# A change to a kernel

A Trainium2 kernel in raw Bass. Each change is traced through the code before it is run; then its result is given, and at the end why.

## The inputs

From the reference program:

~~~python
kernel_name = 'mk_decoder_preln_d1_seqx_r8_98e815'
~~~

The reference program's inputs, by name, type and shape:

~~~text
x: float32 [32, 128, 128]
ctx_1024: float32 [32, 128, 128]
L0_attn_W_query: float32 [128, 128]
L0_attn_W_key: float32 [128, 128]
L0_attn_W_value: float32 [128, 128]
L0_xattn_w_q: float32 [128, 128]
L0_xattn_b_q: float32 [128]
L0_xattn_w_k: float32 [128, 128]
L0_xattn_b_k: float32 [128]
L0_xattn_w_v: float32 [128, 128]
L0_xattn_b_v: float32 [128]
L0_xattn_w_o: float32 [128, 128]
L0_xattn_b_o: float32 [128]
L0_ffn_gate_w: float32 [8, 128]
L0_ffn_w1: float32 [8, 128, 512]
L0_ffn_b1: float32 [8, 512]
L0_ffn_w2: float32 [8, 512, 128]
L0_ffn_b2: float32 [8, 128]
~~~

## The kernel

This version passes the check below. Parts that the changes do not touch are left out, as marked.

~~~python
from contextlib import ExitStack
import concourse.bass as bass
from concourse import mybir
F32 = mybir.dt.float32
F32R = mybir.dt.float32r
BF16 = mybir.dt.bfloat16
U32 = mybir.dt.uint32
ALU = mybir.AluOpType
ACT = mybir.ActivationFunctionType
AX_X = mybir.AxisListType.X
P = 128
NB = 4
TOK = NB * P
HEADS = 16
DH = P // HEADS
GROUPS = 4
HPG = HEADS // GROUPS
UNITS = NB * GROUPS
EXPERTS = 8
KF = 4
STEPS = EXPERTS * KF
RING = 3
LAG = 2
AHEAD = 5
MASKED = -1e30
# ... lines 26 to 32 stand in the diff
        eng.wait_ge(sem, value)
def before(p, n, ring):
    return STEPS * p + max(n - ring + 1, 0)
def decoder_layer(nc, x, ctx_in, Wq_s, Wk_s, Wv_s, w_q, b_q, w_k, b_k, w_v, b_v, w_o, b_o,
# ... lines 37 to 39 left out
    SCALE_S = float(P) ** -0.5
# ... lines 41 to 44 left out
    with ExitStack() as stack:
        def sb(name, shape, dt=F32):
            return stack.enter_context(nc.sbuf_tensor(name, shape, dt))
        def sem(name):
            return stack.enter_context(nc.semaphore(name))
        identf = sb("identf", [P, P])
        identb = sb("identb", [P, P], BF16)
        maskb = sb("maskb", [P, P], BF16)
        head_rows = sb("head_rows", [P, HEADS], BF16)
        expert_rows = sb("expert_rows", [P, EXPERTS], F32R)
        q_hi_sel = sb("q_hi_sel", [P, GROUPS, P], F32R)
        q_lo_sel = sb("q_lo_sel", [P, GROUPS, P], F32R)
        k_hi_sel = sb("k_hi_sel", [P, GROUPS, P], F32R)
        k_lo_sel = sb("k_lo_sel", [P, GROUPS, P], F32R)
        minus_half = sb("minus_half", [P, NB])
        expert_no = sb("expert_no", [P, EXPERTS])
        Aqk = sb("Aqk", [P, P])
        wvs = sb("wvs", [P, P])
# ... lines 63 to 75 left out
        X = sb("X", [P, 2, NB, P])
        C = sb("C", [P, NB, P])
        xn = sb("xn", [P, NB, P])
# ... lines 79 to 89 stand in the diff
        Qst = sb("Qst", [P, GROUPS, TOK], F32R)
        Kbd = sb("Kbd", [P, 2, GROUPS, HPG, P], F32R)
        Qbd = sb("Qbd", [P, 2, GROUPS, HPG, P], F32R)
        Vpad = sb("Vpad", [P, 2, HEADS, P])
        smx = sb("smx", [P, NB])
        nmx = sb("nmx", [P, NB])
        sden = sb("sden", [P, NB])
        srden = sb("srden", [P, NB])
# ... lines 98 to 117 left out
        h_full, Gb, yt, yacc = work[:, 0:RING, :], work[:, 3:5, :], work[:, 5, :], work[:, 6, :]
# ... lines 119 to 132 left out
        def pb(name):
            return stack.enter_context(nc.psum_tensor(name, [P, TOK], F32))
        pS, pT0, pT1, pO, pG, pH0, pH1, pY = (pb(n) for n in ("pS", "pT0", "pT1", "pO", "pG", "pH0", "pH1", "pY"))
# ... lines 136 to 143 stand in the diff
        kbd_in = (sem("kbd_in0"), sem("kbd_in1"))
        qbd_in = (sem("qbd_in0"), sem("qbd_in1"))
        (ln_stat, ln_agg, ln_ve, ln_rstd, xn_ready, xT_ps, cT_ps, g_ps, vs_ps, k_ps, vx_ps, ss_ps, st_kps,
         xnT_ready, cT_ready, gt_ready, vs_ready, khi_ready, klo_ready, vx_ready, smax_done, nmx_ready, p_ready,
         kst_a, kst_d, pt_ps, pts_ready, pvs_ps, srden_done, x1_done, x1b_ready, q_ps, qst_ps, qst_a, qst_d) = (
            sem(n) for n in (
# ... lines 150 to 154 left out
        (s_ps, max_done, m_hi, mcol_ready, mT_ps, mT_ready, st_ps, exp_done, keep_done, vpad_ready, pv_ps,
         o_rec, on_ready, ot_ps, ot_ready, wo_ps, x2_done, st3_done, mv3_done, ve3_done, rs3_done, x3n_ready,
         x3T_ps, x3hi_ready, x3T_ready, x3_ready) = (
            sem(n) for n in (
# ... lines 159 to 161 left out
        (lg_ps, lg_copied, top_done, topi_done, ex_in_done, ex_done, topf_done, gate_step, gcol_ready, gT_ps,
         gT_ready, gb_ps, gb_ready, up_ps, relu_done, lo_ready, dn_ps, y_scaled, y_added, oT_ps, out_ready) = (
            sem(n) for n in (
# ... lines 165 to 168 left out
        def wait_apart(eng, sem, value):
            if not isinstance(value, int):
                value = eng.to_reg(value)
                eng.wait_ge(selected, 1)
# ... lines 173 to 178 stand in the diff
            return t[:, :].rearrange("p (b n) -> p b n", b=NB)
        @block.sync
        def _(sp):
            sp.dma_start(X[:, 0, :, :], x_v[0]).then_inc(x_in, 16)
            wts = ((Gb[:, 0, 0:P], Wq_s), (Gb[:, 0, P:2 * P], Wk_s), (wvs[:, :], Wv_s), (wqx[:, :], w_q),
                   (wkx[:, :], w_k), (wvx[:, :], w_v), (wo[:, :], w_o), (bv[:, :], b_v.partition_broadcast(P)),
                   (bo[:, :], b_o.partition_broadcast(P)))
            for dst, src in wts:
                sp.dma_start(dst, src).then_inc(wts_in, 16)
            sp.wait_ge(zeroed, 1)
# ... lines 189 to 191 left out
            for r, src in rows:
                sp.dma_start(small[r:r + src.shape[0], :], src).then_inc(rows_in, 16)
            sp.dma_start(C[:, :, :], ctx_v[0]).then_inc(c_in, 16)
            sp.wait_ge(cast_done, 1)
            sp.wait_ge(aqk_ps, 1)
            sp.dma_start(w_stage, w1.rearrange("e h f -> h e f")).then_inc(w1_in, 16)
            def spread(bd, st, slot, b, done):
                for j in range(HPG):
                    sp.dma_start(bd[32 * j:32 * j + 32, slot, :, j, :].bitcast(F32),
                                 st[32 * j:32 * j + 32, :, b * P:(b + 1) * P].bitcast(F32)).then_inc(done[slot], 16)
            def transfers(c, last, experts):
                if not last:
# ... lines 204 to 210 stand in the diff
                spread(Kbd, Kst, 0, 0, kbd_in)
                spread(Kbd, Kst, 1, 1, kbd_in)
                wait_apart(sp, pvs_ps, c + 1)
                if not last:
                    sp.dma_start(C[:, :, :], ctx_v[bass.ds(c + 1, 1)].rearrange("a p b d -> p (a b) d")).then_inc(c_in, 16)
                wait_apart(sp, qst_a, 2 * c + 2)
                wait_apart(sp, qst_d, 2 * c + 2)
                wait_apart(sp, st_ps, UNITS * c)
                spread(Qbd, Qst, 0, 0, qbd_in)
                spread(Qbd, Qst, 1, 1, qbd_in)
                if not experts:
                    sp.wait_ge(w_lo, EXPERTS)
                    sp.dma_start(w_stage.rearrange("p e (k n) -> p e k n", k=KF),
                                 w2.rearrange("e (k p) h -> p e k h", p=P)).then_inc(w2_in, 16)
# ... lines 225 to 234 left out
            def store(p):
                wait_apart(sp, out_ready, p + 1)
                src = x2[:, bass.ds((p + 1) % 2, 1), :, :].rearrange("p a b d -> p (a b) d")
                sp.dma_start(out_v[bass.ds(p, 1)].rearrange("a p b d -> p (a b) d"), src).then_inc(out_done, 16)
            transfers(0, False, False)
            transfers(1, False, True)
            with sp.Fori(2, CHUNKS - 1) as c:
                transfers(c, False, True)
            transfers(CHUNKS - 1, True, True)
            store(CHUNKS - 1)
            sp.wait_ge(out_done, 16 * CHUNKS)
# ... lines 246 to 252 stand in the diff
            pool.memset(PT[:, :, :], 0.0)
            pool.memset(yacc[:, :], 0.0)
            pool.memset(V4[:, :, :], 0.0)
            pool.memset(minus_half[:, :], -0.5)
            for e in range(EXPERTS):
# ... lines 258 to 266 stand in the diff
                    (yacc[:, :], slice(0, 4, 2)),
                    (V4[:, :, :].rearrange("p b n -> p (b n)"), slice(1, 4, 2)))
            for t, copies in pick:
                v = t.rearrange("p (h i d) -> p h i d", h=HEADS, d=DH)[:, :, copies, :]
                pool.affine_select(out=v, in_=v, compare_op=ALU.not_equal, fill=1.0, base=0,
                                   pattern=[[-DH, HEADS], [0, 2], [-1, DH]], channel_multiplier=1)
# ... lines 273 to 286 stand in the diff
            def fill_vpad(c, b):
                wait_apart(pool, pv_ps, UNITS * c + GROUPS * (b - 1))
                wait_apart(pool, vx_ready, c + 1)
                w = P + 2 * DH
                for half in range(2):
                    flat = Vpad[:, b % 2, 8 * half:8 * half + 8, :].rearrange("p h n -> p (h n)")
                    vals = V4[:, b, 64 * half:64 * half + 64].rearrange("p (h d) -> p h d", d=DH)
                    pool.tensor_copy(flat[:, 0:7 * w].rearrange("p (h n) -> p h n", n=w)[:, :, 0:DH], vals[:, 0:7, :])
                    ins = pool.tensor_copy(flat[:, 7 * w:7 * w + DH], vals[:, 7, :])
                ins.then_inc(vpad_ready, 1)
            def keep_causal(c, u):
                wait_apart(pool, exp_done, UNITS * c + u + 1)
                v = PT[:, u % 2, :].rearrange("p (h q) -> p h q", h=HPG)
                pool.affine_select(out=v, in_=v, compare_op=ALU.is_ge, fill=0.0, base=0,
                                   pattern=[[0, HPG], [1, P]], channel_multiplier=-1).then_inc(keep_done, 1)
            def expert_step(p, n):
                e, r = divmod(n - 6, KF)
                if r == 0 and 1 <= e < EXPERTS:
                    pool.wait_ge(y_scaled, EXPERTS * p + e + 1)
                    pool.tensor_tensor(yacc[:, :], yacc[:, :], yt[:, :], ALU.add).then_inc(y_added, 1)
                    pool.wait_ge(y_added, (EXPERTS - 1) * p + e)
# ... lines 308 to 313 left out
            def body(c, last, experts):
                p = c - 1
                def step(n):
                    if experts:
                        expert_step(p, n)
                for n in range(7):
# ... lines 320 to 326 stand in the diff
                for b in range(NB):
                    ins = pool.tensor_tensor(X_of(c)[:, b, :], X_of(c)[:, b, :], bo[:, :], ALU.add)
                ins.then_inc(x1b_ready, 1)
                for n in range(7, A_STEPS):
                    step(n)
                for u in range(UNITS):
                    b, g = divmod(u, GROUPS)
                    keep_causal(c, u)
                    if g == 1 and 2 <= b + 1 < NB:
                        fill_vpad(c, b + 1)
                    if g == 2 and b >= 1:
                        third_power(c, b - 1)
                    if u == NORM_UNIT + 1 and not last:
                        norm_power(2 * c + 3)
                    step(A_STEPS + u)
                step(31)
                step(32)
                third_power(c, NB - 1)
# ... lines 345 to 351 stand in the diff
            with pool.Fori(2, CHUNKS - 1) as c:
                body(c, False, True)
            body(CHUNKS - 1, True, True)
            for n in range(STEPS + 3):
                expert_step(CHUNKS - 1, n)
        @block.scalar
        def _(act):
            def copy(dst, src):
                return act.activation(dst, src, ACT.Copy)
            def expert_step(p, n):
                if n < STEPS:
                    act.wait_ge(up_ps, STEPS * p + n + 1)
                    wait(act, dn_ps, before(p, n, RING))
                    act.activation(h_hi[:, n % RING, :], pH[n % 2][:, :], ACT.Relu, bias=cols[:, B1 + n:B1 + n + 1])
                    wait(act, lo_ready, before(p, n, RING))
                    act.activation(h_full[:, n % RING, :], pH[n % 2][:, :], ACT.Relu,
                                   bias=cols[:, B1 + n:B1 + n + 1]).then_inc(relu_done, 1)
                if n % KF == 3 and n < STEPS:
                    e = n // KF
                    act.wait_ge(gb_ps, EXPERTS * p + e + 1)
                    wait(act, y_scaled, EXPERTS * p + max(e - 1, 0))
                    copy(Gb[:, e % 2, :], pG[:, :]).then_inc(gb_ready, 1)
            def gates_T(p):
                act.wait_ge(gT_ps, p + 1)
                wait(act, gb_ps, EXPERTS * p)
                copy(gT[:, :], pG[:, :]).then_inc(gT_ready, 1)
# ... lines 378 to 387 left out
            def first_T(c):
                act.wait_ge(xT_ps, 2 * c + 1)
                copy(xnT[:, :], pT0[:, :]).then_inc(xnT_ready, 1)
            def gates_exp(p):
                act.wait_ge(ex_in_done, p + 1)
                act.activation(ex[:, :, :], ex[:, :, :], ACT.Exp).then_inc(ex_done, 1)
            def weights_hi(n):
                e = n % EXPERTS
                act.wait_ge(w1_in if n < EXPERTS else w2_in, 16)
                dst = w1_hi[:, e] if n < EXPERTS else w2_hi[:, e].rearrange("p k n -> p (k n)")
                copy(dst, w_stage[:, e, :]).then_inc(w_hi, 1)
            def body(c, last, experts):
                p = c - 1
                def step(n):
                    if experts:
                        expert_step(p, n)
                    elif n in W_STEPS:
                        weights_hi(W_STEPS.index(n))
                act.wait_ge(g_ps, c + 1)
                copy(GT, pS[:, :]).then_inc(gt_ready, 1)
# ... lines 408 to 433 stand in the diff
                step(9)
                act.wait_ge(q_ps, c + 1)
# ... lines 436 to 439 left out
                wait(act, s_ps, UNITS * c)
# ... lines 441 to 450 left out
                def o_T(b):
                    act.wait_ge(ot_ps, NB * c + b + 1)
                    wait(act, x3T_ps, NB * c + b)
                    copy(OT[:, :], pG[:, 0:P]).then_inc(ot_ready, 1)
                m_T(0)
                for u in range(UNITS):
                    b, g = divmod(u, GROUPS)
                    act.wait_ge(st_ps, UNITS * c + u + 1)
                    wait(act, pv_ps, UNITS * c + u - 1)
                    act.activation(PT[:, u % 2, :], pT[u % 2][:, :], ACT.Exp, scale=SCALE_X).then_inc(exp_done, 1)
                    if g == 0 and b >= 2:
                        third_T(c, b - 2)
                    if g == 1 and b >= 1:
                        o_T(b - 1)
                    if g == 3 and b + 1 < NB:
                        m_T(b + 1)
# ... lines 467 to 478 stand in the diff
                body(c, False, True)
            body(CHUNKS - 1, True, True)
            gates_exp(CHUNKS - 1)
            gates_T(CHUNKS - 1)
            for n in range(STEPS):
# ... lines 484 to 496 stand in the diff
                ins.then_inc(ln_stat, 1)
                wait_apart(dve, ln_stat, i)
                for b in range(NB):
                    ins = dve.bn_aggr(mv1[:, b, :], st1[:, b, :])
# ... lines 501 to 514 stand in the diff
            dve.tensor_copy(gw[:, :], pH0[:, 2 * P + GW:2 * P + GW + EXPERTS]).then_inc(setup_cp, 1)
            norm_apply(X_of(0), 1)
            dve.wait_ge(aqk_ps, 1)
            dve.tensor_copy(Aqk[:, :], pH1[:, 0:P]).then_inc(aqk_ready, 1)
            def weights_lo(n):
                e = n % EXPERTS
                hi, lo = (w1_hi[:, e], w1_lo[:, e]) if n < EXPERTS else (
# ... lines 522 to 535 stand in the diff
                if e == 0:
                    wait(dve, oT_ps, p)
                else:
                    wait(dve, y_added, (EXPERTS - 1) * p + e - 1)
                dve.scalar_tensor_tensor(out=(yacc if e == 0 else yt)[:, :], in0=pY[:, :],
                                         scalar=cols[:, B2 + e:B2 + e + 1], in1=Gb[:, e % 2, :],
                                         op0=ALU.add, op1=ALU.mult).then_inc(y_scaled, 1)
            def expert_step(p, n):
                e, r = divmod(n - LAG - KF + 1, KF)
                if r == 0 and e >= 0:
                    expert_scale(p, e)
                if n < STEPS:
                    dve.wait_ge(relu_done, STEPS * p + n + 1)
                    wait(dve, dn_ps, before(p, n, RING))
                    dve.tensor_tensor(h_lo[:, n % RING, :], h_full[:, n % RING, :], h_hi[:, n % RING, :].bitcast(F32),
                                      ALU.subtract).then_inc(lo_ready, 1)
# ... lines 552 to 555 left out
            def third_x2(c, b):
# ... lines 557 to 559 left out
                if b == 0:
                    wait(dve, out_done, 16 * (c - 1))
                dve.tensor_tensor(v, pG[:, 0:P], X_of(c)[:, b, :], ALU.add).then_inc(x2_done, 1)
# ... lines 563 to 568 left out
            def third_norm(c, b):
                dve.wait_ge(rs3_done, NB * c + b + 1)
                wait(dve, x3T_ps, NB * c + b)
                v = x2[:, bass.ds((c + 1) % 2, 1), b, :].rearrange("p a d -> p (a d)")
                dve.tensor_scalar(x3n[:, :], v, mv3[:, 0:1], rs3[:, :], ALU.subtract, ALU.mult).then_inc(x3n_ready, 1)
# ... lines 574 to 579 stand in the diff
                dve.tensor_tensor(lo, x3T[:, b * P:(b + 1) * P], hi.bitcast(F32), ALU.subtract).then_inc(x3_ready, 1)
            def gates_softmax(c):
                wait_apart(dve, lg_copied, c + 1)
                for b in range(NB):
                    ins = dve.max(top[:, b, :], lg[:, b, :])
                ins.then_inc(top_done, 1)
# ... lines 586 to 588 left out
            def gates_top(c):
                for b in range(NB):
                    ins = dve.max_index(topi[:, b, :], top[:, b, :], lg[:, b, :])
                ins.then_inc(topi_done, 1)
                dve.wait_ge(topi_done, c + 1)
                dve.tensor_copy(topf[:, :, :], topi[:, :, :]).then_inc(topf_done, 1)
                dve.wait_ge(topf_done, c + 1)
                number = expert_no[:, :].unsqueeze(1).to_broadcast([P, NB, EXPERTS])
                dve.tensor_tensor(is1[:, :, :], number, topf[:, :, 0:1].to_broadcast([P, NB, EXPERTS]), ALU.is_equal)
                dve.tensor_tensor(is2[:, :, :], number, topf[:, :, 1:2].to_broadcast([P, NB, EXPERTS]),
                                  ALU.is_equal).then_inc(gate_step, 1)
                dve.wait_ge(gate_step, 5 * c + 1)
                dve.tensor_tensor(is1[:, :, :], is1[:, :, :], is2[:, :, :], ALU.add)
                dve.wait_ge(ex_done, c + 1)
                dve.tensor_reduce(gden[:, :], ex[:, :, :], AX_X, ALU.add).then_inc(gate_step, 1)
                dve.wait_ge(gate_step, 5 * c + 2)
                dve.reciprocal(grden[:, :], gden[:, :])
                dve.tensor_tensor(is1[:, :, :], is1[:, :, :], ex[:, :, :], ALU.mult).then_inc(gate_step, 1)
                dve.wait_ge(gate_step, 5 * c + 3)
                dve.tensor_tensor(gate[:, :, :], is1[:, :, :], grden[:, :].unsqueeze(2).to_broadcast([P, NB, EXPERTS]),
                                  ALU.mult).then_inc(gate_step, 1)
                dve.wait_ge(gate_step, 5 * c + 4)
                both = gcol[:, 0:2 * EXPERTS * NB].rearrange("p (b n) -> p b n", b=NB)
                hi = both[:, :, 0:EXPERTS]
                wait(dve, gT_ps, c)
                dve.tensor_copy(hi.bitcast(F32R), gate[:, :, :]).then_inc(gate_step, 1)
                dve.wait_ge(gate_step, 5 * c + 5)
                dve.tensor_tensor(both[:, :, EXPERTS:2 * EXPERTS], gate[:, :, :], hi, ALU.subtract).then_inc(gcol_ready, 1)
            def body(c, last, experts):
                p = c - 1
                def step(n):
                    if experts:
                        expert_step(p, n)
# ... lines 622 to 629 stand in the diff
                def low(ps, bias, i):
                    dve.wait_ge(ps, c + 1)
                    dve.wait_ge(qkhi_ready, i)
                    dve.scalar_tensor_tensor(out=qk_lo[:, :], in0=pT0[:, :], scalar=cols[:, bias:bias + 1],
# ... lines 634 to 675 stand in the diff
                step(8)
                step(9)
# ... lines 678 to 682 left out
                def unit_max(t):
                    b, g = divmod(t, GROUPS)
                    dve.wait_ge(s_ps, UNITS * c + t + 1)
                    bank = pO if t in SECOND_BANK else pS
                    dve.tensor_reduce(mx[:, b % 2, GROUPS * g:GROUPS * g + HPG], tiles(bank), AX_X,
                                      ALU.max).then_inc(max_done, 1)
                    if g == GROUPS - 1:
                        dve.wait_ge(max_done, UNITS * c + t + 1)
                        wait(dve, mT_ps, NB * c + b)
                        dve.tensor_scalar(mcol[:, 0:HEADS], mx[:, b % 2, :], -1.0, None, ALU.mult).then_inc(m_hi, 1)
                        dve.wait_ge(m_hi, NB * c + b + 1)
                        dve.scalar_tensor_tensor(out=mcol[:, HEADS:2 * HEADS], in0=mx[:, b % 2, :], scalar=-1.0,
                                                 in1=mcol[:, 0:HEADS], op0=ALU.mult,
# ... lines 696 to 702 stand in the diff
                    wait(dve, ot_ps, i - 1)
                    dve.tensor_tensor(On[:, :].rearrange("p (h d) -> p h d", h=HEADS), heads[:, :, 0:DH],
                                      rden[:, :].unsqueeze(2).to_broadcast([P, HEADS, DH]),
                                      ALU.mult).then_inc(on_ready, 1)
# ... lines 707 to 714 left out
                for u in range(UNITS):
# ... lines 716 to 724 left out
                    step(A_STEPS + u)
                    if g == 0 and b >= 1:
                        normalise(b - 1)
                    if u == NORM_UNIT and not last:
# ... lines 729 to 735 stand in the diff
                third_x2(c, NB - 1)
                step(33)
                third_norm(c, NB - 1)
                third_T(c, NB - 1)
                if experts:
                    out_add(p)
                dve.wait_ge(lg_ps, c + 1)
# ... lines 743 to 755 left out
        def _(pe):
# ... lines 757 to 761 left out
            def up(p, n):
                e, k = divmod(n, KF)
                if n == 0:
                    pe.wait_ge(x3_ready, NB * (p + 1))
                wait(pe, relu_done, before(p, n, 2))
# ... lines 767 to 771 left out
            def down(p, n):
                e, k = divmod(n, KF)
                pe.wait_ge(lo_ready, STEPS * p + n + 1)
                if k == 0:
                    wait(pe, y_scaled, EXPERTS * p + e)
                rh, rl = h_hi[:, n % RING, :], h_lo[:, n % RING, :]
                wh, wl = w2_hi[:, e, k, :], w2_lo[:, e, k, :]
                pe.matmul(pY[:, :], wh, rh, start=(k == 0), stop=False)
                pe.matmul(pY[:, :], wl, rh, start=False, stop=False)
                pe.matmul(pY[:, :], wh, rl, start=False, stop=(k == KF - 1)).then_inc(dn_ps, 1)
            def expert_step(p, n):
                if n < STEPS:
                    up(p, n)
                if LAG <= n < STEPS + LAG:
                    down(p, n - LAG)
                if n % KF == 3 and n < STEPS:
                    e = n // KF
                    pe.wait_ge(gT_ready, p + 1)
                    take_G(gb_ready, EXPERTS * p + e + 1)
                    pe.matmul(pG[:, :], expert_rows[:, e:e + 1].to_broadcast([P, P]), gT[:, :],
                              start=True, stop=True).then_inc(gb_ps, 1)
            def transposes(bank, src, done):
                for b in range(NB):
                    mm = pe.transpose(cols_of(bank, b), src(b), identf[:, :])
                mm.then_inc(done, 1)
            def products(bank, lhsT, rhs, done):
                for b in range(NB):
                    mm = pe.matmul(cols_of(bank, b), lhsT(b), rhs(b), start=True, stop=True)
                mm.then_inc(done, 1)
            def gates_T(p):
                pe.wait_ge(gcol_ready, p + 1)
                take_G(gT_ready, p + 1)
                transposes(pG, lambda b: gcol[:, 2 * EXPERTS * b:2 * EXPERTS * b + P], gT_ps)
            def out_T(p):
                pe.wait_ge(y_added, (EXPERTS - 1) * (p + 1))
                take_G(out_ready, p + 1)
                transposes(pG, lambda b: cols_of(yacc, b), oT_ps)
            def first_T(c):
# ... lines 810 to 834 stand in the diff
                    pe.matmul(bank[:, :], lo_sel[:, g, :], qk_lo[:, :], start=False, stop=True).then_inc(done, 1)
                pe.wait_ge(qklo_ready, 2 * c + 1)
# ... lines 837 to 857 stand in the diff
                step(9)
                pe.wait_ge(xnT_ready, 2 * c + 2)
                pe.wait_ge(kst_a, 2 * c + 2)
                pe.matmul(pT0[:, :], wqx[:, :], xnT[:, :], start=True, stop=True).then_inc(q_ps, 1)
# ... lines 862 to 889 left out
                def scores_T(u):
                    b, g = divmod(u, GROUPS)
                    if g == 0:
                        pe.wait_ge(mT_ready, NB * c + b + 1)
                        pe.wait_ge(qbd_in[b % 2], 16 * HPG * (2 * c + b // 2 + 1))
                    wait(pe, exp_done, UNITS * c + u - 1)
                    bank = pT[u % 2]
                    pe.matmul(bank[:, :], Kst[:, g, b * P:(b + 1) * P],
                              Qbd[:, b % 2, g, :, :].rearrange("p h q -> p (h q)"), start=True, stop=False)
                    for j in range(HPG):
                        h = HPG * g + j
                        mm = pe.matmul(bank[:, j * P:(j + 1) * P], head_rows[:, h:h + 1].to_broadcast([P, P]),
                                       mT[:, b % 2, :], start=False, stop=(j == HPG - 1))
                    mm.then_inc(st_ps, 1)
                def values(u):
                    b, g = divmod(u, GROUPS)
                    pe.wait_ge(keep_done, UNITS * c + u + 1)
                    if g == 0:
# ... lines 908 to 918 stand in the diff
                    pe.wait_ge(on_ready, NB * c + b + 1)
                    take_G(ot_ready, NB * c + b + 1)
                    pe.transpose(pG[:, 0:P], On[:, :], identf[:, :]).then_inc(ot_ps, 1)
# ... lines 922 to 924 left out
                def third_T(b):
                    pe.wait_ge(x3n_ready, NB * c + b + 1)
                    take_G(x3T_ready, NB * c + b + 1)
                    pe.transpose(pG[:, 0:P], x3n[:, :], identf[:, :]).then_inc(x3T_ps, 1)
# ... lines 929 to 934 left out
                step(14)
                maxima_T(0)
# ... lines 937 to 945 stand in the diff
                        values(u - 1)
                    if g == 0 and b >= 2:
                        third_T(b - 2)
                    if g == 1 and b >= 1:
                        o_T(b - 1)
                    step(A_STEPS + u)
                    if g == 1 and b >= 1:
                        project(b - 1)
# ... lines 954 to 965 stand in the diff
                pe.wait_ge(x3T_ready, NB * (c + 1))
                take_G(lg_copied, c + 1)
                for b in range(NB):
# ... lines 969 to 975 stand in the diff
                mm = pe.transpose(cols_of(pH0, i), Gb[:, 0, i * P:(i + 1) * P], identf[:, :])
            mm.then_inc(setup_T, 1)
            pe.wait_ge(setup_cp, 1)
            pe.matmul(pH1[:, 0:P], Gb[:, 1, P:2 * P], Gb[:, 1, 2 * P:3 * P], start=True,
# ... lines 980 to 986 stand in the diff
            with pe.Fori(2, CHUNKS - 1) as c:
                last_G[0], last_G[1] = lg_copied, c
                body(c, False, True)
            last_G[0], last_G[1] = lg_copied, CHUNKS - 1
            body(CHUNKS - 1, True, True)
# ... lines 992 to 1013 left out
~~~

## The check

Each version is built for the chip and then run in the instruction-level simulator with its race detector on. The run must end, and the outputs must be finite and agree with the reference within bounds. A version can fail by a data race, a semaphore race, a deadlock, NaN or inf, wrong values, a read of memory that it has not written, or a refusal by the build. The simulator fills memory that was never written with NaN and refuses most reads of bytes that still belong to an earlier tile. The race detector takes semaphore waits and drains, with what follows from them, as order. Queue order serves between TensorE's matmuls and transposes, except in the row-tile case below; on another engine it does not order a compute instruction's write after an earlier compute instruction's read, whatever the distance. It also counts as data races, when nothing orders them, two engines on one PSUM bank and 32-partition quadrant, reads included; two matmuls from different row tiles of one tiling mode into one bank and quadrant; and two Pool instructions in which different Q7 cores both read or both write the same 16 partitions, the cores being counted from each operand's start partition. A wait on an engine's compute instruction covers its earlier compute instructions. Most reads of SBUF or PSUM bytes last written under another tensor's name are refused, padding included.

## Change 1, to the kernel above

~~~diff
--- before.py
+++ after.py
@@ -26,7 +26,7 @@
 EPS = 1e-5
 SECOND_BANK = (1, 3)
 W_STEPS = tuple(range(5, 13)) + tuple(range(20, 28))
-NORM_UNIT = 5
+NORM_UNIT = 1
 A_STEPS = 15
 def wait(eng, sem, value):
     if not isinstance(value, int) or value > 0:
@@ -79,11 +79,11 @@
         PTs = xn
         xnT = sb("xnT", [P, TOK])
         cT = sb("cT", [P, TOK])
-        x3T = cT
         Vs = C
         PT = sb("PT", [P, 2, TOK])
         Ps, GT = PT[:, 0, :], PT[:, 1, :]
         V4 = sb("V4", [P, NB, P])
+        x3T = V4[:, :, :].rearrange("p b n -> p (b n)")
         qk_hi = sb("qk_hi", [P, TOK], F32R)
         qk_lo = sb("qk_lo", [P, TOK], F32R)
         Kst = sb("Kst", [P, GROUPS, TOK], F32R)
@@ -136,8 +136,8 @@
         pT = (pT0, pT1)
         pH = (pH0, pH1)
         pG_b = pG[:, 0:P // 2].bitcast(BF16)
-        zeroed, selected, bd_zeroed, rows_in, wts_in, w1_in, w2_in = (
-            sem(n) for n in ("zeroed", "selected", "bd_zeroed", "rows_in", "wts_in", "w1_in", "w2_in"))
+        zeroed, ident_ready, selected, bd_zeroed, rows_in, wts_in, w1_in, w2_in = (
+            sem(n) for n in ("zeroed", "ident_ready", "selected", "bd_zeroed", "rows_in", "wts_in", "w1_in", "w2_in"))
         cast_done, setup_T, setup_cp, aqk_ps, aqk_ready, w_hi, w_lo, vpad_init, sel_step = (
             sem(n) for n in ("cast_done", "setup_T", "setup_cp", "aqk_ps", "aqk_ready", "w_hi", "w_lo", "vpad_init", "sel_step"))
         x_in, c_in, out_done = sem("x_in"), sem("c_in"), sem("out_done")
@@ -173,6 +173,8 @@
             wait(eng, sem, value)
         def X_of(c):
             return X[:, bass.ds(c % 2, 1), :, :].rearrange("p a b d -> p (a b) d")
+        def O_of(b):
+            return pO[:, 2 * P * (b % 2):2 * P * (b % 2 + 1)]
         def cols_of(t, b):
             return t[:, b * P:(b + 1) * P]
         def tiles(t):
@@ -204,7 +206,7 @@
                     wait_apart(sp, x2_done, NB * c)
                     sp.dma_start(X_of(c + 1), x_v[bass.ds(c + 1, 1)].rearrange("a p b d -> p (a b) d")).then_inc(x_in, 16)
                 if not experts:
-                    sp.wait_ge(bd_zeroed, 1)
+                    sp.wait_ge(bd_zeroed, 2)
                 wait_apart(sp, kst_a, 2 * c + 2)
                 wait_apart(sp, kst_d, 2 * c + 2)
                 wait_apart(sp, s_ps, UNITS * c)
@@ -246,7 +248,10 @@
         @block.gpsimd
         def _(pool):
             pool.memset(Gb[:, 0, 2 * P:3 * P], 0.0).then_inc(zeroed, 1)
-            pool.memset(identf[:, :], 0.0)
+            pool.memset(identf[:, :], 0.0).then_inc(sel_step, 1)
+            pool.wait_ge(sel_step, 1)
+            pool.affine_select(out=identf[:, :], in_=identf[:, :], compare_op=ALU.not_equal, fill=1.0, base=0,
+                               pattern=[[-1, P]], channel_multiplier=1).then_inc(ident_ready, 1)
             pool.memset(maskb[:, :], 0.0)
             pool.memset(head_rows[:, :], 0.0)
             pool.memset(Gb[:, 1, 0:EXPERTS], 0.0)
@@ -258,9 +263,7 @@
                 pool.memset(expert_no[:, e:e + 1], float(e))
             pool.memset(gcol[:, :], 0.0)
             pool.memset(mcol[:, :], 0.0).then_inc(sel_step, 1)
-            pool.wait_ge(sel_step, 1)
-            pool.affine_select(out=identf[:, :], in_=identf[:, :], compare_op=ALU.not_equal, fill=1.0, base=0,
-                               pattern=[[-1, P]], channel_multiplier=1)
+            pool.wait_ge(sel_step, 2)
             pool.affine_select(out=maskb[:, :], in_=maskb[:, :], compare_op=ALU.is_ge, fill=MASKED, base=0,
                                pattern=[[-1, P]], channel_multiplier=1)
             pick = ((PT[:, 0, :], slice(0, 2)), (PT[:, 1, :], slice(2, 4)),
@@ -273,14 +276,14 @@
             for base in (0, -HEADS):
                 pool.affine_select(out=head_rows[:, :], in_=head_rows[:, :], compare_op=ALU.not_equal, fill=1.0,
                                    base=base, pattern=[[-1, HEADS]], channel_multiplier=1).then_inc(sel_step, 1)
-                pool.wait_ge(sel_step, 2 if base == 0 else 3)
+                pool.wait_ge(sel_step, 3 if base == 0 else 4)
             for base in (0, -EXPERTS):
                 v = Gb[:, 1, 0:EXPERTS]
                 pool.affine_select(out=v, in_=v, compare_op=ALU.not_equal, fill=1.0, base=base,
                                    pattern=[[-1, EXPERTS]], channel_multiplier=1).then_inc(sel_step, 1)
                 if base == 0:
-                    pool.wait_ge(sel_step, 4)
-            pool.wait_ge(sel_step, 5)
+                    pool.wait_ge(sel_step, 5)
+            pool.wait_ge(sel_step, 6)
             pool.memset(smx[:, :], 0.0).then_inc(selected, 1)
             def power(ve, rs, n):
                 return pool.tensor_tensor(rs, ve, minus_half[:, 0:n], ALU.pow)
@@ -320,7 +323,7 @@
                     step(n)
                 norm_power(2 * c + 2)
                 if not experts:
-                    pool.wait_ge(vpad_init, 1)
+                    pool.wait_ge(vpad_init, 2)
                 fill_vpad(c, 0)
                 fill_vpad(c, 1)
                 pool.wait_ge(xn_ready, 2 * c + 2)
@@ -345,7 +348,6 @@
                 step(33)
                 step(34)
             norm_power(1)
-            pool.memset(Kbd[:, :, :, :, :].bitcast(F32), 0.0)
             pool.memset(Qbd[:, :, :, :, :].bitcast(F32), 0.0).then_inc(bd_zeroed, 1)
             body(0, False, False)
             body(1, False, True)
@@ -408,26 +410,25 @@
                 act.wait_ge(k_ps, c + 1)
                 wait(act, qst_ps, GROUPS * c)
                 act.activation(qk_hi[:, :], pT0[:, :], ACT.Identity, bias=cols[:, BK:BK + 1]).then_inc(qkhi_ready, 1)
-                step(0)
-                if experts:
-                    gates_exp(p)
-                step(1)
                 for b in range(NB):
                     act.wait_ge(nmx_ready, c + 1)
                     ins = act.activation(cols_of(Ps, b), cols_of(pS, b), ACT.Exp, bias=nmx[:, b:b + 1],
                                          scale=SCALE_S, accum_out=sden[:, b:b + 1])
                 ins.then_inc(p_ready, 1)
+                step(0)
                 kst = stack_evac(Kst, kst_ps, kst_a, c)
                 wait(act, st_ps, UNITS * c)
                 next(kst)
                 if experts:
-                    gates_T(p)
+                    gates_exp(p)
+                step(1)
+                next(kst)
                 step(2)
-                next(kst)
-                step(3)
                 act.wait_ge(pt_ps, c + 1)
                 copy(PTs[:, :, :].rearrange("p b n -> p (b n)"), pO[:, :]).then_inc(pts_ready, 1)
-                for n in range(4, 9):
+                if experts:
+                    gates_T(p)
+                for n in range(3, 9):
                     step(n)
                 act.wait_ge(xT_ps, 2 * c + 2)
                 copy(xnT[:, :], pO[:, :]).then_inc(xnT_ready, 1)
@@ -467,12 +468,14 @@
                     step(A_STEPS + u)
                 third_T(c, NB - 2)
                 step(31)
-                o_T(NB - 1)
                 if not last:
                     first_T(c + 1)
+                o_T(NB - 1)
                 third_T(c, NB - 1)
+            act.wait_ge(sel_step, 2)
+            act.activation(srden[:, 0:1], minus_half[:, 0:1], ACT.Exp)
+            first_T(0)
             act.wait_ge(cast_done, 1)
-            first_T(0)
             body(0, False, False)
             body(1, False, True)
             with act.Fori(2, CHUNKS - 1) as c:
@@ -484,13 +487,6 @@
                 expert_step(CHUNKS - 1, n)
         @block.vector
         def _(dve):
-            dve.wait_ge(selected, 1)
-            dve.tensor_copy(identb[:, :], identf[:, :])
-            for t, src in ((q_hi_sel, PT[:, 0, :]), (q_lo_sel, PT[:, 1, :]),
-                           (k_hi_sel, yacc[:, :]),
-                           (k_lo_sel, V4[:, :, :].rearrange("p b n -> p (b n)"))):
-                dve.tensor_copy(t[:, :, :].rearrange("p g n -> p (g n)"), src)
-            dve.tensor_copy(expert_rows[:, :], Gb[:, 1, 0:EXPERTS]).then_inc(cast_done, 1)
             def norm_stats(src, i):
                 for b in range(NB):
                     ins = dve.bn_stats(st1[:, b, :], src[:, b, :])
@@ -501,14 +497,32 @@
                 ins.then_inc(ln_agg, 1)
                 dve.wait_ge(ln_agg, i)
                 dve.tensor_scalar(ve1[:, :], mv1[:, :, 1], EPS, None, ALU.add).then_inc(ln_ve, 1)
-            def norm_apply(src, i):
+            def norm_apply(src, i, batches=range(NB)):
                 dve.wait_ge(ln_rstd, i)
-                for b in range(NB):
+                for b in batches:
                     ins = dve.tensor_scalar(xn[:, b, :], src[:, b, :], mv1[:, b, 0:1], rs1[:, b:b + 1],
                                             ALU.subtract, ALU.mult)
-                ins.then_inc(xn_ready, 1)
+                if b == NB - 1:
+                    ins.then_inc(xn_ready, 1)
+            def vpad_constants():
+                dve.memset(Vpad[:, :, :, :], 0.0).then_inc(vpad_init, 1)
+                dve.wait_ge(vpad_init, 1)
+                for s in range(2):
+                    for h in range(HEADS):
+                        c0 = 2 * DH * (h % 8) + DH
+                        ins = dve.memset(Vpad[:, s, h, c0:c0 + DH], 1.0)
+                ins.then_inc(vpad_init, 1)
+            vpad_constants()
+            dve.memset(Kbd[:, :, :, :, :].bitcast(F32), 0.0).then_inc(bd_zeroed, 1)
             dve.wait_ge(x_in, 16)
             norm_stats(X_of(0), 1)
+            dve.wait_ge(selected, 1)
+            dve.tensor_copy(identb[:, :], identf[:, :])
+            for t, src in ((q_hi_sel, PT[:, 0, :]), (q_lo_sel, PT[:, 1, :]),
+                           (k_hi_sel, yacc[:, :]),
+                           (k_lo_sel, V4[:, :, :].rearrange("p b n -> p (b n)"))):
+                dve.tensor_copy(t[:, :, :].rearrange("p g n -> p (g n)"), src)
+            dve.tensor_copy(expert_rows[:, :], Gb[:, 1, 0:EXPERTS]).then_inc(cast_done, 1)
             dve.wait_ge(setup_T, 1)
             dve.tensor_copy(Gb[:, 1, P:3 * P], pH0[:, 0:2 * P])
             dve.tensor_copy(cols[:, :], pH0[:, 2 * P:2 * P + 64])
@@ -522,14 +536,6 @@
                     t[:, e].rearrange("p k n -> p (k n)") for t in (w2_hi, w2_lo))
                 dve.wait_ge(w_hi, n + 1)
                 dve.tensor_tensor(lo, w_stage[:, e, :], hi.bitcast(F32), ALU.subtract).then_inc(w_lo, 1)
-            def vpad_constants():
-                dve.memset(Vpad[:, :, :, :], 0.0).then_inc(setup_cp, 1)
-                dve.wait_ge(setup_cp, 2)
-                for s in range(2):
-                    for h in range(HEADS):
-                        c0 = 2 * DH * (h % 8) + DH
-                        ins = dve.memset(Vpad[:, s, h, c0:c0 + DH], 1.0)
-                ins.then_inc(vpad_init, 1)
             def expert_scale(p, e):
                 dve.wait_ge(dn_ps, STEPS * p + KF * (e + 1))
                 dve.wait_ge(gb_ready, EXPERTS * p + e + 1)
@@ -574,6 +580,7 @@
             def third_T(c, b):
                 dve.wait_ge(x3T_ps, NB * c + b + 1)
                 dve.wait_ge(x3hi_ready, NB * c + b + 1)
+                dve.wait_ge(vpad_ready, NB * c + b + 1)
                 dve.tensor_copy(x3T[:, b * P:(b + 1) * P], pG[:, 0:P]).then_inc(x3T_ready, 1)
                 dve.wait_ge(x3T_ready, NB * c + b + 1)
                 hi, lo = (t[:, bass.ds(c % 2, 1), b * P:(b + 1) * P].rearrange("p a n -> p (a n)") for t in (x3_hi, x3_lo))
@@ -622,8 +629,6 @@
                     elif n in W_STEPS:
                         weights_lo(W_STEPS.index(n))
                 dve.wait_ge(cT_ps, c + 1)
-                wait(dve, lg_ps, c)
-                wait(dve, x3_ready, NB * c)
                 dve.tensor_copy(cT[:, :], pT1[:, :]).then_inc(cT_ready, 1)
                 dve.wait_ge(vs_ps, c + 1)
                 dve.tensor_copy(Vs[:, :, :].rearrange("p b n -> p (b n)"), pO[:, :]).then_inc(vs_ready, 1)
@@ -634,42 +639,41 @@
                                              in1=qk_hi[:, :].bitcast(F32), op0=ALU.add,
                                              op1=ALU.subtract).then_inc(qklo_ready, 1)
                 low(k_ps, BK, 2 * c + 1)
+                dve.wait_ge(ss_ps, c + 1)
+                dve.tensor_reduce(smx[:, :], tiles(pS), AX_X, ALU.max).then_inc(smax_done, 1)
+                dve.wait_ge(smax_done, c + 1)
+                dve.tensor_scalar(nmx[:, :], smx[:, :], -SCALE_S, None, ALU.mult).then_inc(nmx_ready, 1)
                 dve.wait_ge(vx_ps, c + 1)
-                wait(dve, vpad_ready, NB * c)
+                wait(dve, lg_ps, c)
+                wait(dve, x3_ready, NB * c)
                 dve.tensor_tensor(V4[:, :, :], tiles(pT1), bv[:, :].unsqueeze(1).to_broadcast([P, NB, P]),
                                   ALU.add).then_inc(vx_ready, 1)
                 if experts:
                     gates_softmax(p)
-                step(0)
-                dve.wait_ge(ss_ps, c + 1)
-                dve.tensor_reduce(smx[:, :], tiles(pS), AX_X, ALU.max).then_inc(smax_done, 1)
-                dve.wait_ge(smax_done, c + 1)
-                dve.tensor_scalar(nmx[:, :], smx[:, :], -SCALE_S, None, ALU.mult).then_inc(nmx_ready, 1)
-                if experts:
-                    gates_top(p)
-                step(1)
                 def stack(dst, ps, done, g):
                     dve.wait_ge(ps, GROUPS * c + g + 1)
                     dve.tensor_copy(dst[:, g, :], pT1[:, :]).then_inc(done, 1)
                 wait(dve, st_ps, UNITS * c)
+                step(0)
                 stack(Kst, kst_ps, kst_d, 1)
-                step(2)
+                if experts:
+                    gates_top(p)
+                step(1)
                 stack(Kst, kst_ps, kst_d, 3)
                 dve.wait_ge(p_ready, c + 1)
                 dve.reciprocal(srden[:, :], sden[:, :]).then_inc(srden_done, 1)
+                step(2)
                 step(3)
-                if not experts:
-                    vpad_constants()
-                step(4)
                 dve.wait_ge(srden_done, c + 1)
                 dve.wait_ge(pvs_ps, c + 1)
                 for b in range(NB):
                     ins = dve.scalar_tensor_tensor(out=X_of(c)[:, b, :], in0=cols_of(pS, b), scalar=srden[:, b:b + 1],
                                                    in1=X_of(c)[:, b, :], op0=ALU.mult, op1=ALU.add)
                 ins.then_inc(x1_done, 1)
-                step(5)
+                step(4)
                 wait_apart(dve, x1_done, c + 1)
                 norm_stats(X_of(c), 2 * c + 2)
+                step(5)
                 step(6)
                 norm_apply(X_of(c), 2 * c + 2)
                 step(7)
@@ -696,7 +700,7 @@
                                                  op1=ALU.subtract).then_inc(mcol_ready, 1)
                 def normalise(b):
                     i = NB * c + b + 1
-                    heads = pO[:, 0:2 * P].rearrange("p (h n) -> p h n", h=HEADS)
+                    heads = O_of(b).rearrange("p (h n) -> p h n", h=HEADS)
                     dve.wait_ge(pv_ps, UNITS * c + GROUPS * (b + 1))
                     dve.reciprocal(rden[:, :], heads[:, :, DH]).then_inc(o_rec, 1)
                     dve.wait_ge(o_rec, i)
@@ -729,7 +733,9 @@
                         wait_apart(dve, x_in, 16 * (c + 2))
                         norm_stats(X_of(c + 1), 2 * c + 3)
                     if u == NORM_UNIT + 1 and not last:
-                        norm_apply(X_of(c + 1), 2 * c + 3)
+                        norm_apply(X_of(c + 1), 2 * c + 3, range(2))
+                    if u == NORM_UNIT + 2 and not last:
+                        norm_apply(X_of(c + 1), 2 * c + 3, range(2, NB))
                 third_T(c, NB - 2)
                 normalise(NB - 1)
                 step(31)
@@ -810,25 +816,27 @@
                 pe.wait_ge(xn_ready, 2 * c + 1)
                 wait(pe, exp_done, UNITS * c)
                 transposes(pT0, lambda b: xn[:, b, :], xT_ps)
+            def context_T(c):
                 pe.wait_ge(c_in, 16 * (c + 1))
                 transposes(pT1, lambda b: C[:, b, :], cT_ps)
+            def self_queries(c):
+                pe.wait_ge(xnT_ready, 2 * c + 1)
+                wait(pe, max_done, UNITS * c)
+                pe.matmul(pS[:, :], Aqk[:, :], xnT[:, :], start=True, stop=True).then_inc(g_ps, 1)
+            def self_values(c):
+                wait(pe, on_ready, NB * c)
+                products(pO, lambda b: cols_of(xnT, b), lambda b: wvs[:, :], vs_ps)
             def body(c, last, experts):
                 p = c - 1
                 def step(n):
                     if experts:
                         expert_step(p, n)
-                pe.wait_ge(xnT_ready, 2 * c + 1)
-                wait(pe, max_done, UNITS * c)
-                pe.matmul(pS[:, :], Aqk[:, :], xnT[:, :], start=True, stop=True).then_inc(g_ps, 1)
-                wait(pe, on_ready, NB * c)
-                products(pO, lambda b: cols_of(xnT, b), lambda b: wvs[:, :], vs_ps)
                 pe.wait_ge(cT_ready, c + 1)
                 pe.matmul(pT0[:, :], wkx[:, :], cT[:, :], start=True, stop=True).then_inc(k_ps, 1)
+                pe.wait_ge(gt_ready, c + 1)
+                products(pS, lambda b: cols_of(xnT, b), lambda b: cols_of(GT, b), ss_ps)
                 products(pT1, lambda b: cols_of(cT, b), lambda b: wvx[:, :], vx_ps)
                 step(0)
-                pe.wait_ge(gt_ready, c + 1)
-                products(pS, lambda b: cols_of(xnT, b), lambda b: cols_of(GT, b), ss_ps)
-                step(1)
                 def stack(hi_sel, lo_sel, g, done):
                     bank = pT[g % 2]
                     pe.matmul(bank[:, :], hi_sel[:, g, :], qk_hi[:, :], start=True, stop=False)
@@ -837,21 +845,21 @@
                 stack(k_hi_sel, k_lo_sel, 0, kst_ps)
                 pe.wait_ge(vx_ready, c + 1)
                 stack(k_hi_sel, k_lo_sel, 1, kst_ps)
-                if experts:
-                    gates_T(p)
-                step(2)
+                step(1)
                 pe.wait_ge(kst_a, 2 * c + 1)
                 stack(k_hi_sel, k_lo_sel, 2, kst_ps)
                 pe.wait_ge(kst_d, 2 * c + 1)
                 stack(k_hi_sel, k_lo_sel, 3, kst_ps)
-                step(3)
+                step(2)
                 pe.wait_ge(p_ready, c + 1)
                 pe.wait_ge(vs_ready, c + 1)
                 transposes(pO, lambda b: cols_of(Ps, b), pt_ps)
-                step(4)
+                if experts:
+                    gates_T(p)
+                step(3)
                 pe.wait_ge(pts_ready, c + 1)
                 products(pS, lambda b: PTs[:, b, :], lambda b: Vs[:, b, :], pvs_ps)
-                for n in range(5, 9):
+                for n in range(4, 9):
                     step(n)
                 pe.wait_ge(xn_ready, 2 * c + 2)
                 transposes(pO, lambda b: xn[:, b, :], xT_ps)
@@ -908,11 +916,11 @@
                         pe.wait_ge(vpad_ready, NB * c + b + 1)
                         if b == 0:
                             pe.wait_ge(max_done, UNITS * c + SECOND_BANK[-1] + 1)
-                        wait(pe, on_ready, NB * c + b)
+                        wait(pe, on_ready, NB * c + b - 1)
                     for j in range(HPG):
                         h = HPG * g + j
                         half = h // 8
-                        mm = pe.matmul(pO[:, half * P:(half + 1) * P], PT[:, u % 2, j * P:(j + 1) * P],
+                        mm = pe.matmul(cols_of(O_of(b), half), PT[:, u % 2, j * P:(j + 1) * P],
                                        Vpad[:, b % 2, h, :], start=(h % 8 == 0), stop=(h % 8 == 7))
                     mm.then_inc(pv_ps, 1)
                 def o_T(b):
@@ -937,9 +945,9 @@
                 scores(4)
                 for u in range(UNITS):
                     b, g = divmod(u, GROUPS)
+                    scores_T(u)
                     if u + AHEAD < UNITS:
                         scores(u + AHEAD)
-                    scores_T(u)
                     if g == 3 and b + 1 < NB:
                         maxima_T(b + 1)
                     if u >= 1:
@@ -954,12 +962,17 @@
                 values(UNITS - 1)
                 third_T(NB - 2)
                 step(31)
+                if not last:
+                    first_T(c + 1)
                 o_T(NB - 1)
                 step(32)
+                if not last:
+                    context_T(c + 1)
                 project(NB - 1)
                 step(33)
                 if not last:
-                    first_T(c + 1)
+                    self_queries(c + 1)
+                    self_values(c + 1)
                 third_T(NB - 1)
                 if experts:
                     out_T(p)
@@ -969,7 +982,7 @@
                     mm = pe.matmul(pG[:, b * EXPERTS:(b + 1) * EXPERTS], cols_of(x3T, b), gw[:, :],
                                    start=True, stop=True)
                 mm.then_inc(lg_ps, 1)
-            pe.wait_ge(selected, 1)
+            pe.wait_ge(ident_ready, 1)
             pe.wait_ge(wts_in, 16 * 9)
             pe.wait_ge(rows_in, 16 * 5)
             for i in range(3):
@@ -980,7 +993,10 @@
                       stop=True).then_inc(aqk_ps, 1)
             pe.wait_ge(cast_done, 1)
             first_T(0)
+            context_T(0)
             pe.wait_ge(aqk_ready, 1)
+            self_queries(0)
+            self_values(0)
             body(0, False, False)
             pe.wait_ge(w_lo, 2 * EXPERTS)
             body(1, False, True)
~~~

### Trace

**1. Hunks in order**
- `NORM_UNIT` goes from 5 to 1, so the next chunk's norm runs earlier (DVE, Pool).
- `x3T` aliases `V4` instead of `cT`.
- New semaphore `ident_ready`.
- `O_of(b)`: `pO` columns 0:256 or 256:512 by parity of b.
- SP waits `bd_zeroed` 2.
- Pool builds `identf` first; the `sel_step` counts shift by one.
- Pool waits `vpad_init` 2; the `Kbd` memset leaves Pool.
- ACT body reordered: Exp earlier, `gates_exp` and `gates_T` later; `first_T` before `o_T(NB-1)`.
- ACT setup: a warm-up Exp into `srden[:, 0:1]`; `first_T(0)` before `cast_done`.
- DVE setup: `vpad_constants` and the `Kbd` memset come first, the casts after `norm_stats`; `norm_apply` takes `batches`.
- DVE `third_T` waits `vpad_ready`; the `lg_ps` and `x3_ready` waits move from the `cT` copy to the `V4` write; DVE body reordered.
- `normalise` reads `O_of(b)`; `norm_apply` is split over two units.
- PE: `context_T`, `self_queries`, `self_values` are split off into the tail of the previous chunk; body reordered.
- PE `values` waits `on_ready` one less and writes `O_of(b)`; `scores_T(u)` precedes `scores`; setup waits `ident_ready`.

**2. `pO` in `values` against `normalise`.** `pO` is `[P, TOK]` F32: 512 × 4 = 2048 bytes per partition. The Trainium skill, page "PSUM — Partial Sum Buffer", gives a bank as 2 KiB, so both `O_of` halves lie in one bank. It warns that another address in the same bank and quadrant still collides. Both accesses cover 128 partitions, hence all four quadrants.

Chunk 0, PE side, at g == 0: `wait(pe, on_ready, NB * c + b - 1)`.
- b = 0 (`values(0)`): value −1, skipped by `wait`.
- b = 1 (`values(4)`): value 0, skipped, since `wait` needs `value > 0`. The old value was 1.
- b = 2 (`values(8)`): value 1, which covers `normalise(0)` only.
- b = 3 (`values(12)`): value 2, which covers `normalise(0)` and `normalise(1)` only.

DVE side: `normalise(0)` waits `pv_ps >= 4`, that is `values(3)`, then reads `pO[:, 0:256]` in `dve.reciprocal` and `dve.tensor_tensor(On...)`, and increments `on_ready` to 1. It is issued at u = 4, after `step(A_STEPS + 4)`.

**3. Does another wait put `values(4)` after `normalise(0)`?** `values(4)` writes `pO[:, 256:384]` in trip u = 5. PE waits up to that point:
- Trip u = 4: `scores_T(4)` (`mT_ready` 2, `qbd_in`, `exp_done` 3), `scores(9)`, `values(3)`, `step(19)`. In chunk 0 `experts` is False, so the step is empty on PE.
- Trip u = 5: `scores_T(5)` waits `exp_done >= 4`, from ACT's Exp of unit 3, which waits `st_ps` and `pv_ps >= 2`.
- `values(4)` waits `keep_done >= 5`, from Pool `keep_causal(0, 4)` after `exp_done >= 5`. ACT before that Exp runs `m_T(1)` at u = 3, needed by PE before `values(3)`. Pool before it runs `norm_power(3)` at u = 2, which follows DVE's `norm_stats` at u = 1. All of this precedes `normalise(0)`.
- `vpad_ready >= 2` comes from `fill_vpad(0, 1)`, before the unit loop.
- `o_T(0)` waits `on_ready >= 1`, but in the loop `values(u - 1)` stands above `if g == 1 and b >= 1: o_T(b - 1)`. At u = 5 it comes after `values(4)`.
- `scores(10)` at u = 5: its waits are left out (lines 862 to 889), as is the place of `unit_max` in the DVE loop (lines 716 to 724). `SECOND_BANK = (1, 3)` sends unit 10 to `pS`, whose last reader is `unit_max(9)`. That follows `scores(9)`, issued at PE u = 4 before `values(3)`.

No printed line orders the TensorE write of `values(4)` after the VectorE reads of `normalise(0)`. The reverse order is impossible, because `normalise(0)` waits only `pv_ps >= 4`, and `values(4)` makes it 5. The two engines are on one bank and quadrant without order, which the check counts as a data race. The same holds for b = 2 against `normalise(1)` and b = 3 against `normalise(2)`.

**4. Accumulation in `O_of(b)`.** `start=(h % 8 == 0)`: heads 0 to 7 finish in half 0 before head 8 starts half 1. A start clears bits over the bank but leaves data, and no two groups are open together, so the sums are right.

**5. Pool setup counts.** `sel_step`: identf memset 1, mcol memset 2, `head_rows` 3 and 4, `Gb` selects 5 and 6. The waits 1, 2, 3, 4, 5, 6 match, and Pool is the only producer. PE's setup transposes need `identf`, covered by `ident_ready`. DVE's `identb` copy waits `selected`, which is later on Pool and covers the select.

**6. ACT warm-up.** `act.wait_ge(sel_step, 2)` covers the `minus_half` memset, an earlier Pool instruction. `srden[:, 0:1]` is next written by DVE after `p_ready >= 1`, a later ACT instruction, so the writes are ordered. exp(−0.5) is finite. `first_T(0)` waits `xT_ps >= 1`, and PE issues it after `cast_done`.

**7. `bd_zeroed`, `vpad_init`, `setup_cp`.** `bd_zeroed` has two producers, DVE for `Kbd` and Pool for `Qbd`. The printed wait is for 2, which needs both. `vpad_init` gets 1 from the zero memset and 2 from the last ones memset; DVE waits 1, Pool waits 2. The removed block took `setup_cp` 2 with it; PE's wait for 1 now has a single producer. DVE's casts wait `selected`, which Pool raises before `norm_power(1)` with no wait on DVE, so no cycle forms.

**8. `x3T` on `V4`.** It is a view under the same tensor name. DVE `third_T(c, b)` writes `V4[:, b]` after `vpad_ready >= NB*c + b + 1`, i.e. after `fill_vpad(c, b)` read it. The next `V4` write waits `lg_ps >= c` (PE's read) and `x3_ready >= NB*c` (DVE's read). `third_T(c-1, 3)` has already waited `vpad_ready >= NB*c`, which replaces the removed wait. The `cT` copy follows `cT_ps`, which is after PE's earlier reads of `cT` in matmul order.

**9. PE tail.** `first_T(c+1)` waits `exp_done >= UNITS*(c+1)` before writing `pT0`, and that also frees `pT1` for `context_T`. `self_values(c+1)` waits `on_ready >= NB*(c+1)`, covering `normalise(3)`. ACT's `first_T(c+1)` precedes its `o_T(3)`, matching PE's order. The split `norm_apply` increments `xn_ready` once: `range(2)` ends at b = 1, `range(2, NB)` at b = 3. Its write of `xn` (= `PTs`) follows DVE's wait on `pvs_ps`.

**10. Body reorder.** ACT's Exp needs `nmx_ready`; DVE needs `ss_ps`, now issued by PE right after `k_ps` and `gt_ready`. `vx_ps` products write `pT1` after `cT_ready`. For c ≥ 1, DVE `gates_top` needs `ex_done`; ACT reaches `gates_exp` after `next(kst)`, needing `kst_ps` g = 0, and `ex_in_done` from `gates_softmax`, earlier on DVE. PE `gates_T` follows `pt_ps`, and ACT copies `PTs` before its `gates_T`. No cycle shows in the printed lines, and these trips come after chunk 0 in any case.

**11. Weighing.** Setup counts, the alias and the reorder close on printed lines. The first open fault is in chunk 0, unit 4: `values(4)` writing `pO[:, 256:384]` unordered with `normalise(0)` reading `pO[:, 0:256]` in the same bank. It comes from a missing wait rather than from timing, and it repeats for three values of b per chunk. The unprinted waits of `scores` leave a small doubt. The forecast is a data race by PSUM bank conflict.

Verdict before the run: it fails with a data race (chance of passing: 7 in 100).

### Result

The version failed with a data race.

~~~text
PsumBankConflict: PSUM bank conflict (core 0): PE WRITE(pO) and the earlier DVE READ(pO) both use PSUM bank 3, partitions 0-31, and nothing orders them: the earlier instruction is DVE instruction #122 and engine PE is only synchronized with DVE instructions through #121.
Prior Instruction I-2494 : DVE Reciprocal wait:S[pv_ps]>=4 out=[dt.float32@rden_set:[[16, 128], [1, 16]]] in=[dt.float32@pO_set+8:[[512, 128], [16, 16]]]  update:S[o_rec]++1
Current Instruction I-4367 :  PE Matmult wait:S[vpad_ready]>=2 out=[dt.float32@pO_set+256:[[512, 128], [1, 128]]] in=[dt.float32@Vpad_set+2048:[[4096, 128], [1, 128]], dt.float32@PT_set:[[1024, 128], [1, 128]]] start_tensor_calc=True stop_tensor_calc=False tile_size=(128, 128) tile_position=(0, 0) 
~~~

## Trying a fix

Steps 2 and 3 found it: I-4367 is `values(4)` writing `pO` from column 256, I-2494 the `dve.reciprocal` of `normalise(0)`. Both halves are PSUM bank 3. The lowered `on_ready` wait set it off; it must again cover `normalise(b - 1)`, since all eight banks are taken.

~~~diff
--- before.py
+++ after.py
@@ -917,5 +917,5 @@
                         if b == 0:
                             pe.wait_ge(max_done, UNITS * c + SECOND_BANK[-1] + 1)
-                        wait(pe, on_ready, NB * c + b - 1)
+                        wait(pe, on_ready, NB * c + b)
                     for j in range(HPG):
                         h = HPG * g + j
~~~

`values(4)` now waits for `on_ready` 1, which follows both reads of `normalise(0)`; b = 2 and 3 gain the same order, and b = 0 waits for the previous chunk. A cycle is unlikely: `normalise(b - 1)` needs only `values(4 * b - 1)`, issued a trip earlier, and `scores(u + AHEAD)` still precedes `values(u - 1)`. The remaining risk is a fault hidden in the reordered chunks or in left-out lines, which keeps the chance below certainty. Chance of passing: 85 in 100.

The patched version passed the check.

The pass confirms that restoring the `on_ready` count supplies the missing order; the patched version was not run on a chip. It cures the fault and gives up the overlap of `values(4 * b)` with `normalise(b - 1)`, so `O_of` no longer buys any; it could go. The forecast's "needs only `values(4 * b - 1)`" is false: `normalise` also has `wait(dve, ot_ps, i - 1)`, met by an earlier `o_T`.

## Why change 1 failed

The Trainium skill, page "PSUM — Partial Sum Buffer", asks for order between two engines on one bank and quadrant, even on disjoint columns. Before the change, `wait(pe, on_ready, NB * c + b)` gave it. A run on a chip would go wrong when the accesses overlap (not run): the page reports `PSUM_COLLISION`, status 1004, and mostly wrong read data.

The trace in hindsight. The forecast before the first run was right, and steps 2 and 3 decided it.

Step 3 slips once: "The reverse order is impossible, because `normalise(0)` waits only `pv_ps >= 4`". The reverse order is not enforced, but it is possible: nothing printed stops `values(4)` from finishing before the reciprocal starts.

The result settles the doubt in steps 3 and 11 on the unprinted waits of `scores(10)`: they reach DVE #121 at most. Step 3's remarks on `m_T(1)` and `unit_max(9)`, and step 10's on `next(kst)` and `ex_in_done`, rested on left-out lines. The conflicts named for b = 2 and 3 were not shown by a run; the restored wait orders them too, and the patched version passed.

To carry over. When a change double-buffers a PSUM tensor by column halves and relaxes the writer's wait by one, compute the bytes per partition first. Halves inside one 2 KiB bank on the same quadrants still need the TensorE write and the other engine's read ordered against each other, whichever comes first.
